# A change to a kernel

A Trainium2 kernel in raw Bass. Each change is traced through the code before it is run; then its result is given, and at the end why.

## The inputs

From the reference program:

~~~python
kernel_name = 'mk_gnn_preln_d4_gnn_r16_704b61'
~~~

The reference program's inputs, by name, type and shape:

~~~text
x: float32 [512, 512]
src: int32 [16384]
dst: int32 [16384]
edge_type_2: int32 [16384]
edge_weight: float32 [16384]
node_vec1: float32 [512, 1]
L0_gnn_W_gcn: float32 [2, 512, 512]
L0_gnn_b_gcn: float32 [2, 512]
L0_gnn_W_mlp: float32 [2, 512, 512]
L0_gnn_b_mlp: float32 [2, 512]
L1_gnn_f_w1: float32 [64, 16]
L1_gnn_f_b1: float32 [16]
L1_gnn_f_w2: float32 [16, 16]
L1_gnn_f_b2: float32 [16]
L1_gnn_s1_w: float32 [4, 16, 512]
L1_gnn_s1_b: float32 [4, 512]
L1_gnn_b1_w: float32 [4, 16, 512]
L1_gnn_b1_b: float32 [4, 512]
L1_gnn_wq: float32 [4, 512, 512]
L1_gnn_bq: float32 [4, 512]
L1_gnn_wk: float32 [4, 512, 512]
L1_gnn_bk: float32 [4, 512]
L1_gnn_wv: float32 [4, 512, 512]
L1_gnn_bv: float32 [4, 512]
L1_gnn_wo: float32 [4, 512, 512]
L1_gnn_bo: float32 [4, 512]
L1_gnn_s2_w: float32 [4, 16, 512]
L1_gnn_s2_b: float32 [4, 512]
L1_gnn_b2_w: float32 [4, 16, 512]
L1_gnn_b2_b: float32 [4, 512]
L1_gnn_m_w1: float32 [4, 512, 512]
L1_gnn_m_b1: float32 [4, 512]
L1_gnn_m_w2: float32 [4, 512, 512]
L1_gnn_m_b2: float32 [4, 512]
L2_gnn_W: float32 [512, 512]
L2_gnn_b: float32 [512]
L2_gnn_diffusion_weights: float32 [4]
L3_gnn_basis1: float32 [30, 512, 512]
L3_gnn_att1: float32 [2, 30]
L3_gnn_gate_w1: float32 [2, 512, 1]
L3_gnn_root1: float32 [512, 512]
L3_gnn_bias1: float32 [512]
L3_gnn_basis2: float32 [30, 512, 512]
L3_gnn_att2: float32 [2, 30]
L3_gnn_gate_w2: float32 [2, 512, 1]
L3_gnn_root2: float32 [512, 512]
L3_gnn_bias2: float32 [512]
~~~

## The kernel

This version passes the check below. Parts that the changes do not touch are left out, as marked.

~~~python
from contextlib import ExitStack
import concourse.bass as bass
from concourse import mybir
ALU = mybir.AluOpType
ACT = mybir.ActivationFunctionType
AX = mybir.AxisListType
F32 = mybir.dt.float32
F32R = mybir.dt.float32r
I32 = mybir.dt.int32
I16 = mybir.dt.int16
U8 = mybir.dt.uint8
P = 128
NODES = 512
D = 512
NT = NODES // P
KT = D // P
EDGES = 16384
ET = EDGES // P
BODY = 4
TURNS = ET // BODY
SLOTS = 2 * BODY
HALF = P // 2
# ... lines 23 to 26 left out
BITS = TURNS.bit_length()
WORDS = UNITS // WORD
SURE = TURNS
NEXT = SURE + 2 * WORD
# ... lines 31 to 36 stand in the diff
FREQS = 32
# ... lines 38 to 43 stand in the diff
GROUPS = 4
ROWS_IN_GROUP = STRIPS
RUN = GROUPS * ROWS_IN_GROUP
SET_ROWS = QUADS * RUN
# ... lines 48 to 61 left out
class Tiles:
    def __init__(self, names, base, banks=None):
        self.at = {n: j for j, n in enumerate(names)}
        self.base, self.n, self.banks = base, len(names), banks
        self.end = base + len(names)
    def bank(self, name):
        return self.banks[name] if self.banks else self.at[name] % RING
# ... lines 69 to 84 left out
def program(nc, x_d, src_d, dst_d, type_d, w_d, noise_d, l0, l1, l2, l3, out_d, mix_d, ct_d, x_s):
    top = ExitStack()
    with top:
        def sb(name, shape, dt=F32, ctx=top):
            return ctx.enter_context(nc.sbuf_tensor(name, shape, dt))
        def sem(name):
            return top.enter_context(nc.semaphore(name))
        pre = Tiles(["tab", "flag", "rank", "words"], 0, {"tab": 4, "flag": 5, "rank": 6, "words": 5})
        n0 = Tiles([("T", t) for t in range(4)] + ["vecs", "deg"] + [("V", m) for m in range(4)] + ["dinv", "z1", "c0"]
                   + [("Y", t) for t in range(4)] + ["z2"] + [("H", 0, t) for t in range(4)] + [("G", t) for t in range(4)]
                   + [("C", 0), ("C", 1), ("U", 0), ("C", 2), ("U", 1), ("C", 3), ("U", 2), ("U", 3)]
                   + [("H", 1, t) for t in range(4)], pre.end)
        n0.banks = {n: (j + 4) % RING for n, j in n0.at.items()}
        order1 = l1_order()
        n1 = Tiles(order1, n0.end)
# ... lines 100 to 111 left out
        hi1 = {n: j for j, n in enumerate(names1)}
# ... lines 113 to 119 left out
        ident = sb("ident", [P, P])
        ones = sb("ones", [P, P])
        sel = sb("sel", [P, 7, P], F32R)
# ... lines 123 to 139 left out
        rden = sb("rden", [P, 2, NT])
        dw = sb("dw", [P, STEPS + 1])
        rdw = sb("rdw", [P, STEPS, NT])
        gwh = sb("gwh", [P, 2, KT, 2], F32R)
# ... lines 144 to 149 stand in the diff
        place = sb("place", [P, 2])
        att = sb("att", [P, 2, 2])
        att_shift = sb("att_shift", [P, 2, WINDOW])
        quad = sb("quad", [P, QSLOTS, ROWS_IN_GROUP, D])
# ... lines 154 to 163 left out
        brow = sb("brow", [P, D], F32R, ctx=cg)
# ... lines 165 to 171 left out
        ec2 = ExitStack()
# ... lines 173 to 198 left out
        unit_hit = sb("unit_hit", [P, 4], F32R, ctx=ec2)
        unit_rank = sb("unit_rank", [P, 2], ctx=ec2)
        unit_first = sb("unit_first", [P, 2], ctx=ec2)
        unit_code = sb("unit_code", [P, 2], ctx=ec2)
# ... lines 203 to 209 stand in the diff
        noise = sb("noise", [2 * FREQS, NODES], ctx=ec2)
        rnd = sb("rnd", [2 * FREQS, NODES], ctx=ec2)
        freq = sb("freq", [2 * FREQS, 1], ctx=ec2)
# ... lines 213 to 231 left out
        both = sb("both", [P, NT, NODES], ctx=ec)
# ... lines 233 to 236 left out
        yp = sb("yp", [P, NT, D], ctx=c1)
        probs_of = [yp, x]
        yT_h = sb("yT_h", [P, KT, NODES], F32R, ctx=c1)
        yT_l = sb("yT_l", [P, KT, NODES], F32R, ctx=c1)
        vm_h = sb("vm_h", [P, NT, D], F32R, ctx=c1)
        vm_l = sb("vm_l", [P, NT, D], F32R, ctx=c1)
        qk_h = sb("qk_h", [P, 2, NODES], F32R, ctx=c1)
        qk_l = sb("qk_l", [P, 2, NODES], F32R, ctx=c1)
# ... lines 245 to 273 left out
        ring = top.enter_context(nc.psum_tensor("ring", [P, RING, 512], F32))
# ... lines 275 to 285 left out
        tile_ready = sem("tile_ready")
        tile_taken = sem("tile_taken")
        hi_ready = sem("hi_ready")
# ... lines 289 to 339 left out
        braw_loaded = sem("braw_loaded")
        brow_hi = sem("brow_hi")
        brow_ready = sem("brow_ready")
# ... lines 343 to 348 stand in the diff
        c_ready = sem("c_ready")
        gate_exp = sem("gate_exp")
        gate_step = sem("gate_step")
# ... lines 352 to 357 left out
        W2 = W1 + 6 * BLOCKS
        W3 = W2 + 1
        slot = lambda w: (w + 2) % 3
        def last_use(w):
            if w < W1:
                return n0.base + n0.at[(("V", 3), ("Y", 3), ("U", 3), ("H", 1, 3))[w]]
            if w < W2:
                i, j = divmod(w - W1, 6)
                return n1.base + i * PER + n1.at[(("v", "q", "k", "o", "M", "X")[j], 3)]
            if w == W2:
                return n2.base + n2.at[("A", 0, 3)]
            l, j = divmod(w - W3, 3)
            return n3.base + n3.at[("Z", l, j, 3) if j < 2 else ("R", l, 3)]
        def block_weight(i, j):
            return l1[("wv", "wq", "wk", "wo", "m_w1", "m_w2")[j]][bass.ds(i, 1)].rearrange("a (t p) n -> p (a t) n", p=P)
# ... lines 373 to 395 left out
        def _(sp):
# ... lines 397 to 405 left out
            for l in range(2):
                for r in range(2):
                    sp.dma_start(att[0:QUADS * BASES, l, r:r + 1], l3["att"][l][r].rearrange("(b a c) -> b a c", a=1, c=1).broadcast_to([BASES, QUADS, 1]),
# ... lines 409 to 413 left out
            def small(dst, src):
                sp.dma_start(dst, src, allow_slow_non_contiguous=True).then_inc(small_loaded, 16)
                n_small[0] += 1
            for l in range(2):
# ... lines 418 to 423 stand in the diff
                small(bias_raw[2 * j:2 * j + 2, :], v.broadcast_to([2, D]))
            small(noise[:], noise_d.rearrange("n a -> a n").broadcast_to([2 * FREQS, NODES]))
            small(fw1[:], l1["f_w1"])
            small(fb1[:], l1["f_b1"].rearrange("(c a) -> c a", a=1))
            for g in range(3):
                small(fw2[:, 32 * g:32 * g + COND], l1["f_w2"])
                small(cb[32 * g:32 * g + COND, :], l1["f_b2"].rearrange("(c a) -> c a", a=1))
            small(dw[:], l2["dw"].rearrange("(a d) -> a d", a=1).broadcast_to([P, STEPS + 1]))
            assert n_small[0] == SMALL
            def load_cond(b, n, ready):
                if ready is not None:
                    sp.wait_ge(cond_ready, ready)
                for k in range(2):
                    w_, b_ = l1[("s", "b")[k] + f"{n + 1}_w"], l1[("s", "b")[k] + f"{n + 1}_b"]
                    for g in range(3):
                        sp.dma_start(craw[32 * g:32 * g + COND, k, :],
                                     w_[bass.ds(b, 1)].rearrange("a c d -> (a c) d")).then_inc(cond_loaded, 16)
                    sp.dma_start(craw[96:98, k, :], b_[bass.ds(b, 1)].broadcast_to([2, D])).then_inc(cond_loaded, 16)
            sp.wait_ge(cond_clear, 1)
            load_cond(0, 0, None)
            def load_group(t, k):
# ... lines 445 to 451 left out
                src = l3["basis"][layer][:, bass.ds(base, SET_ROWS), :].rearrange("b (i x) n -> b i x n", i=QUADS)
                sp.dma_start(quad[0:QUADS * BASES, q, :, :], src[:, :, k * ROWS_IN_GROUP:(k + 1) * ROWS_IN_GROUP, :]
                             ).then_inc(quad_loaded[q], 16)
            def store_set(t):
                sp.wait_ge(set_taken, t + 2)
                layer, base = set_rows(t)
                for r in range(2):
                    rows_of = mix_d[layer, r, bass.ds(base, SET_ROWS), :].rearrange("(k c) n -> c k n", c=STRIPS)
                    for c in range(STRIPS):
# ... lines 461 to 467 stand in the diff
                if g < PASS_GROUPS:
                    load_pass_group(g // GROUPS, g % GROUPS)
                    if g == GROUPS + 2:
# ... lines 471 to 486 left out
            sp.wait_ge(tile_taken, n0.end)
            sp.dma_start(rows(x_s), x[:]).then_inc(x_stored, 16)
            def block_loads(i, nxt, last):
# ... lines 490 to 502 left out
                if last:
                    sp.wait_ge(tile_taken, n1.base + i * PER + n1.at[("PT", HEADS - 1, NT - 1)] + 1)
# ... lines 505 to 514 left out
            sp.wait_ge(tile_taken, n2.base)
# ... lines 516 to 523 left out
            for t in range(NT):
                sp.wait_ge(tile_taken, n3.base + n3.at[("R", 1, t)] + 1)
# ... lines 526 to 528 left out
        def _(pool):
# ... lines 530 to 607 left out
            for j in range(NT):
                pool.wait_ge(tile_taken, n0.base + n0.at[("C", j)] + 1)
# ... lines 610 to 612 left out
                g.tensor_tensor(d, d, ident[:], ALU.add).then_inc(adj_step, 1)
# ... lines 614 to 638 left out
        def _(act):
            a = nc.scalar
            def load_weight(s, source, freed=None):
                if freed is not None:
                    act.wait_ge(tile_ready, freed)
                act.dma_start(wraw[s][:], source).then_inc(weight_loaded[s], 16)
            def high_weight(s, turn_w):
                act.wait_ge(weight_loaded[s], turn_w * 16 + 16)
                a.activation(wh[s][:], wraw[s][:], ACT.Copy).then_inc(weight_hi, 1)
# ... lines 648 to 654 left out
            def take_set(t):
                act.wait_ge(set_stored, t * STORED + STORED)
                act.wait_ge(quad_used, t * GROUPS + GROUPS)
                a.activation(mixed[:], mix_ps[:], ACT.Copy).then_inc(set_taken, 1)
            def bank(T, name):
                return ring[:, T.bank(name), :]
            def high(T, base, name, out, func=ACT.Copy, **kw):
                act.wait_ge(tile_ready, base + (T.at[name] + 1))
                src = bank(T, name)
                if len(out.shape) == 3:
                    src = src.rearrange("p (a b) -> p a b", a=out.shape[1])
                a.activation(out, src, func, **kw).then_inc(hi_ready, 1)
# ... lines 667 to 672 left out
            a.activation(ones_r[:], ones[:], ACT.Copy).then_inc(ones_ready, 1)
            act.wait_ge(dst_loaded, 16)
            act.wait_ge(edges_loaded, 48)
            a.activation(efl[:], eint[:], ACT.Copy).then_inc(edges_cast, 1)
            act.wait_ge(tile_ready, pre.base + pre.at["tab"] + 1)
            a.activation(vals[:, :, 1].bitcast(F32R), ring[:, pre.bank("tab"), 3 * P:4 * P], ACT.Copy).then_inc(whi_ready, 1)
# ... lines 679 to 683 left out
            def distance(s, n, e, count):
                act.wait_ge(onehot_used, n + 1)
                a.activation(ohs[:, s, :], iota[:], ACT.Abs, bias=minus_srcT[:, e]).then_inc(distance_ready, count)
            def same_source(s, n, count):
                act.wait_ge(distance_ready, n + 1)
                a.activation(ohs[:, s, :], ohs[:, s, :].bitcast(F32), ACT.Relu, bias=1.0, scale=-1.0).then_inc(src_ready, count)
            def source_tiles(s, n, turn):
                counts = [ACT_OF[0] + 1] + [b - a for a, b in zip(ACT_OF, ACT_OF[1:])]
                at = lambda u: bass.ds(turn * BODY + u, 1)
# ... lines 693 to 697 left out
            def evict(m, r):
                c = slice(r * HALF, (r + 1) * HALF)
                a.activation(Araw[c, m, :], ring[HALF:P, 2 * r:2 * r + 1, :], ACT.Copy).then_inc(half_act, 1)
                a.activation(CT[1][c, m, :], ring[0:HALF, 2 * r + 1:2 * r + 2, :], ACT.Copy).then_inc(half_act, 1)
# ... lines 702 to 738 left out
            for t in range(NT):
                a.activation(xn0[:, t, :], x[:, t, :], ACT.Relu, bias=nmean[:, t:t + 1], scale=rstd[:, t:t + 1]).then_inc(h0_hi, 1)
# ... lines 741 to 754 left out
            act.wait_ge(tile_taken, n0.base + n0.at["z1"] + 1)
            a.activation(sil[0][:], sil[1][:], ACT.Exp, scale=-1.0).then_inc(emb_act, 1)
            for m in range(NT):
                act.wait_ge(deg_step, 7 + m)
                a.activation(An_h[:, m, :], Araw[:, m, :], ACT.Copy).then_inc(deg_act, 1)
# ... lines 760 to 766 left out
            def leak(l, t):
                act.wait_ge(tile_ready, n0.base + n0.at[("H", l, t)] + 1)
                if t >= 2 or l:
                    act.wait_ge(leaky_ready, 4 * l + t - 1)
                a.activation(slope[:, t % 2, :], bank(n0, ("H", l, t)), ACT.Copy, scale=0.01).then_inc(slope_ready, 1)
            for t in range(NT):
                leak(0, t)
                act.wait_ge(leaky_ready, t + 1)
                a.activation(hb_h[1][:, t, :], hv[:, t % 2, :], ACT.Copy).then_inc(hi_ready, 1)
            for m in range(KT):
                high(n0, n0.base, ("G", m), hb_h[0][:, m, :])
# ... lines 778 to 780 left out
            for m in range(KT):
                high(n0, n0.base, ("U", m), hb_h[1][:, m, :])
# ... lines 783 to 787 left out
            for t in range(NT):
                leak(1, t)
                act.wait_ge(adj_step, 2 * t + 2)
# ... lines 791 to 798 stand in the diff
                    source = weight_source(W1 + 6 * i + j) if last else block_weight(i + j // 6, j % 6)
                    load_weight(j % 3, source, freed)
                def after(name):
                    return b + (n1.at[name] + 1)
                def exps(h):
                    pr = probs_of[h % 2]
                    for j in range(NT):
                        act.wait_ge(tile_taken, after(("s", h, j)))
                        a.activation(pr[:, j, :], pr[:, j, :], ACT.Exp, bias=nmin[:, h % 2, j:j + 1], scale=-1.0,
                                     accum_out=rsum[:, h % 2, j:j + 1]).then_inc(exp_ready, 1)
                def norm_rows(s, t):
                    hi(("T" + s, t), yT_h[:, :, t * P:(t + 1) * P])
# ... lines 811 to 819 stand in the diff
                def probs_T(h):
                    for m in range(NT):
                        hi(("PT", h, m), PT_h[:, m, :])
                def mean_value(h):
                    hi(("PV", h), oT_h[:, h, :])
                def scale_probs(h):
                    act.wait_ge(rden_ready, i * (2 * HEADS) + (2 * h + 2))
                    pr = probs_of[h % 2]
                    for j in range(NT):
                        a.activation(pr[:, j, :], pr[:, j, :], ACT.Copy, scale=rden[:, h % 2, j:j + 1]).then_inc(probs_ready, 1)
# ... lines 830 to 865 left out
                mean_value(HEADS - 1)
                hwi(5)
                for r in range(NT):
# ... lines 869 to 875 stand in the diff
                hwi(6)
            with act.Fori(0, BLOCKS - 1) as i:
                block_highs(i, False)
            block_highs(BLOCKS - 1, True)
            lw(W3)
            lw(W3 + 1)
            for t in range(NT):
                high(n2, n2.base, ("T", t), y2T_h[:, :, t * P:(t + 1) * P])
            for t in range(NT):
                high(n2, n2.base, ("A", 0, t), cur_h[:, 0, t, :])
            lw(W3 + 2)
            take_set(SETS - 2)
            for k in range(1, STEPS):
                hw(W3 + k - 1)
                for t in range(NT):
                    high(n2, n2.base, ("A", k, t), cur_h[:, k % 2, t, :], ACT.Identity, scale=rinv[:, t:t + 1])
# ... lines 892 to 895 left out
            for r in range(2):
                a.activation(C_h[:, r, :, :], Cr[r][:], ACT.Copy).then_inc(c_hi, 1)
            for t in range(NT):
                high(n3, n3.base, ("T", t), hT_h[0][:, :, t * P:(t + 1) * P])
            for l in range(2):
                act.wait_ge(tile_ready, n3.base + n3.at[("g", l)] + 1)
                a.activation(ge[:], ring[:, n3.bank(("g", l)), 0:2 * NT], ACT.Exp, scale=-1.0).then_inc(gate_exp, 1)
# ... lines 903 to 918 left out
        def _(dve):
            v = nc.vector
            def f(ap):
                return ap.bitcast(F32)
            def bank(T, name):
                return ring[:, T.bank(name), :]
            def ready(T, base, name):
                dve.wait_ge(tile_ready, base + (T.at[name] + 1))
            def taken(T, base, name):
                dve.wait_ge(tile_taken, base + (T.at[name] + 1))
            def low(T, base, name, hi_count, out, hi, func=None, scalar=None):
                dve.wait_ge(hi_ready, hi_count + 1)
# ... lines 931 to 933 left out
                if func is None:
                    v.tensor_tensor(out, src, f(hi), ALU.subtract).then_inc(tile_taken, 1)
                else:
                    v.scalar_tensor_tensor(out, src, scalar, f(hi), func, ALU.subtract).then_inc(tile_taken, 1)
# ... lines 938 to 941 left out
            def norm_stats(src, t, n):
# ... lines 943 to 947 left out
                v.tensor_scalar(ve[:, t:t + 1], mv[:, t, 1:2], EPS, None, ALU.add).then_inc(ln_var, 1)
            def normalise(out, src, t, n):
                dve.wait_ge(ln_rstd, n + 1)
                v.tensor_scalar(out, src, mv[:, t, 0:1], rstd[:, t:t + 1], ALU.subtract, ALU.mult).then_inc(ln_xn, 1)
# ... lines 952 to 976 left out
            v.tensor_tensor(turn_hit[:], tile_hit[:].unsqueeze(2).broadcast_to([P, HALVES, TURNS]),
                            turn_of[:, 2, :].unsqueeze(1).broadcast_to([P, HALVES, TURNS]), ALU.mult).then_inc(table_ready, 1)
            v.tensor_copy(half_hit[:], tile_hit[:].unsqueeze(2).broadcast_to([P, HALVES, TURNS])).then_inc(table_ready, 1)
# ... lines 980 to 986 left out
            v.tensor_tensor(vals[:, :, 3], tab[:, 3 * P:4 * P], vals[:, :, 1], ALU.subtract).then_inc(tile_taken, 1)
# ... lines 988 to 992 left out
            v.scalar_tensor_tensor(unit_hit[:, 1:3], hits[:, 0:4:2], 1.0, unit_none[:], ALU.min, ALU.max).then_inc(tile_taken, 1)
            ready(pre, pre.base, "rank")
            rank = bank(pre, "rank")
            v.tensor_scalar(unit_rank[:], rank[:, 0:2], float(CENTRE + 1), None, ALU.subtract).then_inc(unit_step, 1)
            v.scalar_tensor_tensor(unit_first[:], rank[:, 2:4], 1.0, first_code[:], ALU.is_equal, ALU.mult).then_inc(tile_taken, 1)
            dve.wait_ge(unit_step, 4)
            for c in range(2):
                v.tensor_scalar(unit_at[:, c, :], iota[:, 0:UNITS], unit_rank[:, c:c + 1], f(unit_hit[:, c + 1:c + 2]), ALU.is_equal, ALU.mult)
                if c == 0:
                    taken(pre, pre.base, "rank")
                    v.tensor_scalar(unit_code[:], unit_first[:], turn_f[:], None, ALU.add).then_inc(unit_step, 1)
            dve.wait_ge(unit_step, 5)
            v.tensor_tensor(unit_codes[:], unit_code[:].unsqueeze(2).broadcast_to([P, 2, WORD]),
                            unit_scale[:].unsqueeze(1).broadcast_to([P, 2, WORD]), ALU.mult).then_inc(unit_step, 1)
            ready(pre, pre.base, "words")
            v.tensor_copy(words[:], bank(pre, "words")[0:1, 0:WORDS + 1]).then_inc(tile_taken, 1)
            dve.wait_ge(tile_taken, pre.end)
            dve.drain().then_inc(flags_ready, 1)
            def selectors():
                v.tensor_scalar(selv[:, 1, :, :], selv[:, 0, :, :], 0.0, None, ALU.is_ge).then_inc(sel_step, 1)
                dve.wait_ge(sel_step, 1)
                v.scalar_tensor_tensor(sel[:].rearrange("p a b -> p (a b)"), selv[:, 0, :, :].rearrange("p a b -> p (a b)"), 1.0,
# ... lines 1015 to 1017 left out
                v.tensor_scalar(minus_odd[:], rowno[:], -1.0, None, ALU.mult).then_inc(sel_step, 1)
                ready(n0, n0.base, "vecs")
                gates = bank(n0, "vecs")[:, 0:4 * KT].rearrange("p (l r k) -> p l k r", l=2, r=2)
# ... lines 1021 to 1026 stand in the diff
                taken(n0, n0.base, "vecs")
                dve.drain().then_inc(sel_step, 1)
            def bias_of_rows():
                ready(n0, n0.base, "c0")
                v.tensor_tensor(bias_raw[0:2, :], bias_raw[0:2, :], bank(n0, "c0")[0:2, :], ALU.add).then_inc(tile_taken, 1)
# ... lines 1032 to 1034 left out
                v.scalar_tensor_tensor(bias_rows[:], f(bias_rows[:]), minus_odd[:], bias_raw[:], ALU.mult, ALU.add).then_inc(sel_step, 1)
            def angles():
                dve.wait_ge(const_ready, 3)
                dve.wait_ge(small_loaded, 16 * SMALL)
                v.tensor_scalar(noise[:], noise[:], freq[:], 1.0 / PERIOD, ALU.mult, ALU.mult).then_inc(emb_step, 1)
                dve.wait_ge(emb_step, 1)
                v.tensor_scalar(noise[:], noise[:], quarter[:], None, ALU.add).then_inc(emb_step, 1)
                dve.wait_ge(emb_step, 2)
                v.tensor_scalar(rnd[:], noise[:], MAGIC, MAGIC, ALU.add, ALU.subtract).then_inc(emb_step, 1)
                dve.wait_ge(emb_step, 3)
                v.tensor_tensor(noise[:], noise[:], rnd[:], ALU.subtract).then_inc(emb_step, 1)
            def silu_argument():
                ready(n0, n0.base, "z1")
                v.tensor_scalar(sil[1][:], bank(n0, "z1")[0:COND, :], fb1[:], None, ALU.add).then_inc(tile_taken, 1)
            def silu():
                dve.wait_ge(emb_act, 2)
                v.tensor_scalar(sil[0][:], sil[0][:], 1.0, None, ALU.add).then_inc(emb_step, 1)
# ... lines 1052 to 1055 left out
            def stack_conditioning():
                xn_c = selv[:, 0, 0:NT, :].rearrange("p a b -> p (a b)")
                ready(n0, n0.base, "z2")
                v.tensor_scalar(xn_c, bank(n0, "z2"), cb[:], None, ALU.add).then_inc(tile_taken, 1)
# ... lines 1060 to 1062 left out
                v.scalar_tensor_tensor(stk[:], f(stk[:]), minus_low[:], xn_c, ALU.mult, ALU.add).then_inc(emb_step, 1)
            def split_cond(n, count):
# ... lines 1065 to 1067 left out
                v.scalar_tensor_tensor(cond[:, 2 * n:2 * n + 2, :], f(cond[:, 2 * n:2 * n + 2, :]), minus_loww[:], craw[:],
                                       ALU.mult, ALU.add).then_inc(cond_ready, 1)
# ... lines 1070 to 1073 left out
            def destination(half, s, e):
                at = iota[:, bass.ds(half * HALF, HALF)]
# ... lines 1076 to 1079 left out
            def evict(m, r, done):
# ... lines 1081 to 1083 left out
                v.tensor_tensor(Araw[c, m, :], ring[HALF:P, 2 * r + 1:2 * r + 2, :], Araw[c, m, :], ALU.add).then_inc(half_dve, 1)
# ... lines 1085 to 1126 left out
            v.tensor_scalar(ve[:], mv[:, :, 1], EPS, None, ALU.add).then_inc(ln_var, NT)
# ... lines 1128 to 1149 left out
            v.tensor_copy(dg[:, 0, :], bank(n0, "deg")[:, 0:2 * NT:2]).then_inc(tile_taken, 1)
# ... lines 1151 to 1155 left out
            for j in range(NT):
                v.tensor_scalar(diag[:, j, :], ident[:], dg[:, 3, j:j + 1], None, ALU.mult).then_inc(deg_step, 1)
# ... lines 1158 to 1160 left out
            v.tensor_copy(D2[:], bank(n0, "dinv")).then_inc(tile_taken, 1)
# ... lines 1162 to 1166 left out
            for m in range(NT):
                dve.wait_ge(deg_act, m + 1)
                v.tensor_tensor(An_l[:, m, :], Araw[:, m, :], f(An_h[:, m, :]), ALU.subtract).then_inc(deg_step, 1)
# ... lines 1170 to 1175 left out
            def counts(j):
# ... lines 1177 to 1181 left out
                v.tensor_tensor(both[:, j, :], C, Csum[:, j, :], ALU.add).then_inc(tile_taken, 1)
# ... lines 1183 to 1188 left out
            def leaky(l, t):
                dve.wait_ge(slope_ready, 4 * l + t + 1)
                v.tensor_tensor(hv[:, t % 2, :], bank(n0, ("H", l, t)), slope[:, t % 2, :], ALU.max).then_inc(leaky_ready, 1)
                dve.wait_ge(leaky_ready, 4 * l + t + 1)
            for t in range(NT):
                leaky(0, t)
                dve.wait_ge(hi_ready, hi0[("H", 0, t)] + 1)
                v.tensor_tensor(hb_l[1][:, t, :], hv[:, t % 2, :], f(hb_h[1][:, t, :]), ALU.subtract).then_inc(tile_taken, 1)
                v.tensor_tensor(CT[0][:, t, :], Csum[:, t, :], CT[1][:, t, :], ALU.subtract).then_inc(ct_ready, 1)
# ... lines 1198 to 1209 left out
            for t in range(NT):
                leaky(1, t)
                v.tensor_tensor(x[:, t, :], x[:, t, :], hv[:, t % 2, :], ALU.add).then_inc(tile_taken, 1)
                if t:
                    block_input(t - 1)
                else:
                    for j in range(NT):
                        dve.wait_ge(cnt_act, j + 1)
                        v.scalar_tensor_tensor(mask[:, j, :], ln_c[:, j, :], 1.0 / SCALE, mask[:, j, :], ALU.mult, ALU.add)
# ... lines 1219 to 1226 left out
            for k in range(STEPS):
                v.tensor_scalar(rdw[:, k, :], rinv[:], dw[:, k + 1:k + 2], None, ALU.mult).then_inc(l2_step, 1)
            with dve.Fori(0, BLOCKS) as i:
                b = i * PER + n1.base
# ... lines 1231 to 1236 stand in the diff
                def conditioned(s, t):
                    n = i * 8 + (8 + 4 * "ab".index(s) + t)
                    dve.wait_ge(ln_mv, n + 1)
                    ready(n1, b, ("S" + s, t))
                    v.scalar_tensor_tensor(yp[:, t, :], xl[:, t, :], mv[:, t, 0:1], bank(n1, ("S" + s, t)), ALU.subtract,
                                           ALU.mult).then_inc(tile_taken, 1)
                    dve.wait_ge(ln_rstd, n + 1)
                    taken(n1, b, ("S" + s, t))
                    ready(n1, b, ("B" + s, t))
                    v.scalar_tensor_tensor(yp[:, t, :], yp[:, t, :], rstd[:, t:t + 1], bank(n1, ("B" + s, t)), ALU.mult,
                                           ALU.add).then_inc(tile_taken, 1)
                def transposed(s, t):
                    c = slice(t * P, (t + 1) * P)
                    lo(("T" + s, t), yT_l[:, :, c], yT_h[:, :, c])
                def value(t):
                    lo(("v", t), vm_l[:, t, :], vm_h[:, t, :])
                def residual(name, t):
                    ready(n1, b, (name, t))
                    v.tensor_tensor(xl[:, t, :], xl[:, t, :], bank(n1, (name, t)), ALU.add).then_inc(tile_taken, 1)
                def masked(h):
                    if h == 1:
                        dve.wait_ge(x_stored, 16)
                    for j in range(NT):
                        ready(n1, b, ("s", h, j))
                        hold()
                        v.tensor_tensor_reduce(out=probs_of[h % 2][:, j, :], in0=bank(n1, ("s", h, j)), in1=mask[:, j, :],
                                               scale=-SCALE, scalar=3e38, op0=ALU.add, op1=ALU.min,
                                               accum_out=nmin[:, h % 2, j:j + 1]).then_inc(tile_taken, 1)
                def inverse_sums(h):
                    n = i * (2 * HEADS) + (2 * h + 1)
                    dve.wait_ge(exp_ready, i * 16 + (4 * h + 4))
                    v.reciprocal(rden[:, h % 2, :], rsum[:, h % 2, :]).then_inc(rden_ready, 1)
# ... lines 1269 to 1277 stand in the diff
                def mean_value(h):
                    lo(("PV", h), oT_l[:, h, :], oT_h[:, h, :])
# ... lines 1280 to 1286 stand in the diff
                conditioned("a", 2)
                transposed("a", 1)
                value(0)
# ... lines 1290 to 1323 left out
                        transposed("b", 0)
                        transposed("b", 1)
                    conditioned("b", t)
# ... lines 1327 to 1333 stand in the diff
                    stats_of(i * 8 + (16 + t), "X", t)
            dve.wait_ge(tile_taken, n2.base)
            dve.wait_ge(x_loaded, 32)
            for t in range(NT):
                v.tensor_tensor(x[:, t, :], x[:, t, :], xl[:, t, :], ALU.add).then_inc(l2_step, 1)
# ... lines 1339 to 1351 left out
            for t in range(NT):
                dve.wait_ge(hi_ready, hi2[("A", 0, t)] + 1)
                v.tensor_scalar(acc2[:, t, :], bank(n2, ("A", 0, t)), dw[:, 0:1], None, ALU.mult).then_inc(l2_step, 1)
                low(n2, n2.base, ("A", 0, t), hi2[("A", 0, t)], cur_l[:, 0, t, :], cur_h[:, 0, t, :])
            for k in range(1, STEPS + 1):
                for t in range(NT):
                    name = ("A", k, t)
                    if k < STEPS:
                        dve.wait_ge(hi_ready, hi2[name] + 1)
# ... lines 1361 to 1368 left out
                    else:
                        ins.then_inc(tile_taken, 1)
            for t in range(NT):
                taken(n2, n2.base, ("A", STEPS, t))
                v.scalar_tensor_tensor(x[:, t, :], acc2[:, t, :], 0.0, x[:, t, :], ALU.max, ALU.add).then_inc(l2_step, 1)
# ... lines 1374 to 1384 left out
            for r in range(2):
                dve.wait_ge(c_hi, r + 1)
                v.tensor_tensor(C_l[:, r, :, :], Cr[r][:], f(C_h[:, r, :, :]), ALU.subtract).then_inc(c_ready, 1)
            for l in range(2):
                dve.wait_ge(gate_exp, l + 1)
                v.tensor_scalar(gate[:], ge[:], 1.0, None, ALU.add).then_inc(tile_taken, 1)
# ... lines 1391 to 1398 left out
                for t in range(NT):
# ... lines 1400 to 1402 left out
                    else:
                        ready(n3, n3.base, name)
                        v.tensor_tensor(x[:, t, :], x[:, t, :], bank(n3, name), ALU.add).then_inc(tile_taken, 1)
        @block.tensor
        def _(pe):
            te = nc.tensor
            def begin(T, base, name):
                j = T.at[name]
                if j >= RING or not isinstance(base, int):
                    pe.wait_ge(tile_taken, base + (j - RING + 1))
                elif j == 0:
                    pe.wait_ge(tile_taken, base)
                return ring[:, T.bank(name), :]
            def taken(T, base, name):
                pe.wait_ge(tile_taken, base + (T.at[name] + 1))
# ... lines 1418 to 1421 left out
            def three(lh, ll, rh, rl):
                return [(lh, rh), (lh, rl), (ll, rh)]
            def cols(ap, k, m):
                return ap[:, k, m * P:(m + 1) * P]
            def bias_to_rows(j, rows_ap):
                return (sel[:, j, :], rows_ap[:])
            def bias_to_columns(j, rows_ap, m):
                return (rows_ap[:, m * P:(m + 1) * P], sel[:, j:j + 1, :].broadcast_to([P, NT, P]))
# ... lines 1430 to 1452 left out
            transposes(ring[:, pre.bank("tab"), :], [efl[:, 0, :], efl[:, 1, :], efl[:, 2, :], ewt[:]]).then_inc(tile_ready, 1)
# ... lines 1454 to 1464 left out
            last.then_inc(tile_ready, 1)
# ... lines 1466 to 1469 left out
            te.matmul(out[:, 2:4], upto_half[:], unit_hit[:, 1:3], start=True, stop=True).then_inc(tile_ready, 1)
# ... lines 1471 to 1477 left out
            last.then_inc(tile_ready, 1)
# ... lines 1479 to 1548 left out
            B = n0.base
            def tile0(name, pairs):
                multiply(begin(n0, B, name), pairs).then_inc(tile_ready, 1)
            def counts(j):
                transposes(begin(n0, B, ("C", j)), [cols(Csum, m, j) for m in range(NT)]).then_inc(tile_ready, 1)
            def products(lh, ll, m, rh, rl):
                return [p for k in range(KT) for p in three(cols(lh, k, m), cols(ll, k, m), rh[:, k, :], rl[:, k, :])]
            for t in range(NT):
# ... lines 1557 to 1563 stand in the diff
            pe.wait_ge(half_act, EVICTS * (HALVES + 1))
            pe.wait_ge(half_dve, EVICTS * (HALVES + 1))
            taken(n0, B, ("T", NT - 1))
            for m in range(KT):
                out = begin(n0, B, ("V", m))
                for k in range(KT):
                    te.matmul(out, cols(wh[s], k, m), hb_h[0][:, k, :], start=k == 0, stop=False)
                    te.matmul(out, cols(wh[s], k, m), hb_l[0][:, k, :], start=False, stop=False)
            out = begin(n0, B, "deg")
            for j in range(NT):
                last = multiply(out[:, 2 * j:2 * j + 2], [(cols(Araw, m, j), ones[:, 0:2]) for m in range(NT)])
            last.then_inc(tile_ready, 1)
            pe.wait_ge(weight_lo, 1)
            for m in range(KT):
                out = ring[:, n0.bank(("V", m)), :]
                for k in range(KT):
                    last = te.matmul(out, cols(wl[s], k, m), hb_h[0][:, k, :], start=False, stop=k == KT - 1)
                last.then_inc(tile_ready, 1)
            pe.wait_ge(deg_step, 2 + NT)
            out = begin(n0, B, "dinv")
            for j in range(NT):
                last = te.matmul(out[:, j * P:(j + 1) * P], ones[:], diag[:, j, :], start=True, stop=True)
            last.then_inc(tile_ready, 1)
            pe.wait_ge(emb_act, 1)
            te.matmul(begin(n0, B, "z1")[0:COND, :], fw1[:], rnd[:], start=True, stop=True).then_inc(tile_ready, 1)
# ... lines 1589 to 1592 left out
            multiply(begin(n0, B, "c0")[0:2, :], [p for k in range(KT) for p in three(bgh[:, k, :], bgl[:, k, :], wh[s][:, k, :], wl[s][:, k, :])]
                     ).then_inc(tile_ready, 1)
# ... lines 1595 to 1599 left out
            te.matmul(begin(n0, B, "z2"), fw2[:], sil[0][:], start=True, stop=True).then_inc(tile_ready, 1)
# ... lines 1601 to 1627 left out
            pe.wait_ge(tile_taken, n1.base)
            pe.wait_ge(emb_step, 9)
            def attention_block(i):
                b = i * PER + n1.base
# ... lines 1632 to 1634 left out
                def done(name):
                    taken(n1, b, name)
                def tile(name, pairs):
                    multiply(begin(n1, b, name), pairs).then_inc(tile_ready, 1)
                def condition(s, t):
# ... lines 1640 to 1642 left out
                    tile(("S" + s, t), [(stk[:, t * P:(t + 1) * P], cond[:, 2 * n, :])])
                    tile(("B" + s, t), [(stk[:, t * P:(t + 1) * P], cond[:, 2 * n + 1, :])])
                def transpose_rows(s, t):
                    done(("B" + s, t))
                    out = begin(n1, b, ("T" + s, t))
                    transposes(out, [cols(yp, t, k) for k in range(KT)]).then_inc(tile_ready, 1)
                def part(out, pairs, first=False, last=False):
                    for n, (l, r) in enumerate(pairs):
                        ins = te.matmul(out, l, r, start=first and n == 0, stop=last and n == len(pairs) - 1)
                    return ins
# ... lines 1653 to 1660 stand in the diff
                    out = begin(n1, b, ("v", t))
                    part(out, [p for k in range(KT) for p in three(cols(yT_h, k, t), cols(yT_l, k, t), w[0][:, k, :], w[1][:, k, :])],
                         first=True)
                    if t == 0:
# ... lines 1665 to 1674 stand in the diff
                        tile(("s", h, j), three(qk_h[:, 0, j * P:(j + 1) * P], qk_l[:, 0, j * P:(j + 1) * P], qk_h[:, 1, :], qk_l[:, 1, :]))
                def probs_T(h):
                    for m in range(NT):
                        if m == 0:
                            pe.wait_ge(probs_ready, i * 16 + (4 * h + 4))
                        out = begin(n1, b, ("PT", h, m))
                        transposes(out, [cols(probs_of[h % 2], j, m) for j in range(NT)]).then_inc(tile_ready, 1)
                def mean_value(h):
                    out = begin(n1, b, ("PV", h))
                    if h == 0:
                        done(("v", NT - 1))
                    for m in range(NT):
                        done(("PT", h, m))
                        last = part(out, three(cols(vm_h, m, h), cols(vm_l, m, h), PT_h[:, m, :], PT_l[:, m, :]),
                                    first=m == 0, last=m == NT - 1)
                    last.then_inc(tile_ready, 1)
# ... lines 1691 to 1698 stand in the diff
                def bank_of(name):
                    return ring[:, n1.bank(name), :]
                block_groups = list(range(BLOCK_SETS * GROUPS))
                def mix_in_block(count):
# ... lines 1703 to 1719 left out
                wq, wk = weight(1), (wh[2], wl[2])
# ... lines 1721 to 1748 left out
                for t in range(2):
                    part(outs[t], head(t, 3), last=True).then_inc(tile_ready, 1)
# ... lines 1751 to 1771 left out
                for t in range(NT):
# ... lines 1773 to 1778 left out
                    last.then_inc(tile_ready, 1)
# ... lines 1780 to 1782 left out
            B = n2.base
            mix_group(SETS - 2, 0)
            mix_group(SETS - 2, 1)
            for t in range(NT):
                pe.wait_ge(y_ready, t + 1)
                transposes(begin(n2, B, ("T", t)), [cols(y2, t, k) for k in range(KT)]).then_inc(tile_ready, 1)
# ... lines 1789 to 1791 left out
            for t in range(NT):
                taken(n2, B, ("T", t))
                multiply(begin(n2, B, ("A", 0, t)), [bias_to_rows(4, bias_rows)] + [p for k in range(KT) for p in
                         three(cols(y2T_h, k, t), cols(y2T_l, k, t), wh[s][:, k, :], wl[s][:, k, :])]).then_inc(tile_ready, 1)
            pe.wait_ge(l2_step, STEPS + NT + 1)
            for k in range(1, STEPS + 1):
# ... lines 1798 to 1800 left out
                for t in range(NT):
                    multiply(begin(n2, B, ("A", k, t)), [p for m in range(NT) for p in
                             ((cols(adj_r, m, t), cur_h[:, c, m, :]), (cols(adj_r, m, t), cur_l[:, c, m, :]))]).then_inc(tile_ready, 1)
            mix_group(SETS - 1, 2)
            mix_group(SETS - 1, 3)
            B = n3.base
            for t in range(NT):
                pe.wait_ge(y_ready, NT + t + 1)
                transposes(begin(n3, B, ("T", t)), [cols(y3, t, k) for k in range(KT)]).then_inc(tile_ready, 1)
            for l in range(2):
# ... lines 1811 to 1813 left out
                for t in range(NT):
                    last = multiply(out[:, 2 * t:2 * t + 2], [p for k in range(KT) for p in
                                    three(cols(h, k, t), cols(hl, k, t), gwh[:, l, k, :], gwl[:, l, k, :])])
                last.then_inc(tile_ready, 1)
                for r in range(2):
                    w = W3 + 3 * l + r
                    pe.wait_ge(weight_lo, w + 1)
                    for t in range(NT):
                        multiply(begin(n3, B, ("Z", l, r, t)), [p for k in range(KT) for p in
                                 three(cols(h, k, t), cols(hl, k, t), wh[slot(w)][:, k, :], wl[slot(w)][:, k, :])]).then_inc(tile_ready, 1)
# ... lines 1824 to 1827 left out
                taken(n3, B, ("Z", l, 1, NT - 1))
                for m in range(NT):
                    if l == 0:
                        pairs = [bias_to_columns(5, bias_rows, m)]
                        pairs += [p for k in range(KT) for p in three(cols(wrh, k, m), cols(wrl, k, m), h[:, k, :], hl[:, k, :])]
                        pairs += [p for r in range(2) for t in range(NT) for p in
                                  three(Z_h[:, r, t, m * P:(m + 1) * P], Z_l[:, r, t, m * P:(m + 1) * P], C_h[:, r, t, :], C_l[:, r, t, :])]
                    else:
                        pairs = [bias_to_rows(6, bias_rows)]
                        pairs += [p for k in range(KT) for p in three(cols(h, k, m), cols(hl, k, m), wrh[:, k, :], wrl[:, k, :])]
# ... lines 1838 to 1844 stand in the diff
_L2 = ["W", "b", "diffusion_weights"]
_L3 = [f"{n}{l}" for l in (1, 2) for n in ("basis", "att", "gate_w", "root", "bias")]
_INS = (["x", "src", "dst", "edge_type_2", "edge_weight", "node_vec1"] + [f"L0_gnn_{n}" for n in _L0]
        + [f"L1_gnn_{n}" for n in _L1] + [f"L2_gnn_{n}" for n in _L2] + [f"L3_gnn_{n}" for n in _L3])
def kernel(**inputs):
# ... lines 1850 to 1864 left out
    l1 = {n: d[f"L1_gnn_{n}"] for n in _L1}
    l2 = {"W": d["L2_gnn_W"], "b": d["L2_gnn_b"], "dw": d["L2_gnn_diffusion_weights"]}
    l3 = {n: [d[f"L3_gnn_{n}{l}"] for l in (1, 2)] for n in ("basis", "att", "gate_w", "root", "bias")}
# ... lines 1868 to 1870 left out
~~~

## The check

Each version is built for the chip and then run in the instruction-level simulator with its race detector on. The run must end, and the outputs must be finite and agree with the reference within bounds. A version can fail by a data race, a semaphore race, a deadlock, NaN or inf, wrong values, a read of memory that it has not written, or a refusal by the build. The simulator fills memory that was never written with NaN and refuses most reads of bytes that still belong to an earlier tile.

## Change 1, to the kernel above

~~~diff
--- before.py
+++ after.py
@@ -31,6 +31,7 @@
 ACT_OF = (1, 3)
 EVICTS = 2
 VECS = 5
+COLUMN_BIASES = ("bq", "bk", "m_b1")
 HEADS = 4
 DH = D // HEADS
 BLOCKS = 4
@@ -38,6 +39,7 @@
 PERIOD = 16
 COND = 16
 BASES = 30
+VEC_ROWS = (VECS + len(COLUMN_BIASES) * BLOCKS) * KT
 QUADS = 4
 STRIPS = 4
 STRIP = P // STRIPS
@@ -144,6 +146,7 @@
         gwl = sb("gwl", [P, 2, KT, 2], F32R)
         bgh = sb("bgh", [P, KT, 2], F32R)
         bgl = sb("bgl", [P, KT, 2], F32R)
+        bias_columns = sb("bias_columns", [P, len(COLUMN_BIASES), BLOCKS * KT])
         ge = sb("ge", [P, 2 * NT])
         gate = sb("gate", [P, 2 * NT])
         quadno = sb("quadno", [P, 1], I32)
@@ -203,7 +206,7 @@
         unit_codes = sb("unit_codes", [P, 2, WORD], F32R, ctx=ec2)
         unit_at = sb("unit_at", [P, 2, UNITS], F32R, ctx=ec2)
         words = sb("words", [1, WORDS + 1], I32, ctx=ec2)
-        vec_rows = sb("vec_rows", [VECS * KT, P], ctx=ec2)
+        vec_rows = sb("vec_rows", [VEC_ROWS, P], ctx=ec2)
         sb("unused", [P, 640], ctx=ec2)
         bias_raw = sb("bias_raw", [P, D], ctx=ec2)
         selv = sb("selv", [P, 2, 7, P], ctx=ec2)
@@ -343,6 +346,7 @@
         exp_ready = sem("exp_ready")
         rden_ready = sem("rden_ready")
         probs_ready = sem("probs_ready")
+        hidden_ready = sem("hidden_ready")
         y_ready = sem("y_ready")
         l2_step = sem("l2_step")
         c_hi = sem("c_hi")
@@ -418,6 +422,9 @@
                 for r in range(2):
                     small(vec_rows[(l * 2 + r) * KT:(l * 2 + r + 1) * KT, :], l3["gate_w"][l][r, :, 0].rearrange("(k p) -> k p", p=P))
             small(vec_rows[(VECS - 1) * KT:VECS * KT, :], l0["b_gcn"][0, :].rearrange("(k p) -> k p", p=P))
+            for j, name in enumerate(COLUMN_BIASES):
+                at = (VECS + j * BLOCKS) * KT
+                small(vec_rows[at:at + BLOCKS * KT, :], l1[name].rearrange("i (k p) -> (i k) p", p=P))
             vecs = [l0["b_mlp"][0:1], l0["b_gcn"][1:2], l0["b_mlp"][1:2]]
             vecs += [b.rearrange("(a d) -> a d", a=1) for b in (l2["b"], l3["bias"][0], l3["bias"][1])]
             for j, v in zip((0, 2, 3, 4, 5, 6), vecs):
@@ -461,7 +468,7 @@
                         part = c * STRIP + r * (STRIP // 2)
                         sp.dma_start(rows_of[c], mixed[part:part + STRIP // 2, :]).then_inc(set_stored, 16)
             def load_biases(i):
-                for j, name in enumerate(("bv", "bq", "bk", "bo", "m_b1", "m_b2")):
+                for j, name in ((0, "bv"), (3, "bo"), (5, "m_b2")):
                     sp.dma_start(braw[2 * j:2 * j + 2, :], l1[name][bass.ds(i, 1)].broadcast_to([2, D])
                                  ).then_inc(braw_loaded, 16)
             for g in range(GROUPS, EARLY_SETS * GROUPS):
@@ -791,8 +798,10 @@
                 a.activation(adj[:, t, :], both[:, t, :], ACT.Copy, accum_out=rowsum[:, 0, t:t + 1]).then_inc(row_sums, 1)
             def block_highs(i, last):
                 b = i * PER + n1.base
-                def hi(name, out, func=ACT.Copy):
-                    high(n1, b, name, out, func)
+                def hi(name, out, func=ACT.Copy, **kw):
+                    high(n1, b, name, out, func, **kw)
+                def column_bias(j, k):
+                    return bias_columns[:, j, bass.ds(i * KT + k, 1)]
                 def hwi(j):
                     high_weight(j % 3, i * 2 + (W1 + j) // 3)
                 def lwi(j, freed):
@@ -811,9 +820,9 @@
                 def value(t):
                     hi(("v", t), vm_h[:, t, :])
                 def query(h):
-                    hi(("q", h), qk_h[:, 0, :])
+                    hi(("q", h), qk_h[:, 0, :], ACT.Identity, bias=column_bias(0, h))
                 def key(h):
-                    hi(("k", h), qk_h[:, 1, :])
+                    hi(("k", h), qk_h[:, 1, :], ACT.Identity, bias=column_bias(1, h))
                 def query_key(h):
                     query(h)
                     key(h)
@@ -869,7 +878,7 @@
                     norm_rows("b", r)
                 lwi(6, after(("o", NT - 1)))
                 for m in range(KT):
-                    hi(("M", m), vm_h[:, m, :], ACT.Relu)
+                    hi(("M", m), vm_h[:, m, :], ACT.Relu, bias=column_bias(2, m))
                 if not last:
                     lwi(7, after(("M", KT - 1)))
                 take_set(t + 1)
@@ -1021,6 +1030,7 @@
                 bias = bank(n0, "vecs")[:, 4 * KT:5 * KT].unsqueeze(2).broadcast_to([P, KT, 2])
                 v.tensor_copy(gwh[:], gates).then_inc(sel_step, 1)
                 v.tensor_copy(bgh[:], bias).then_inc(sel_step, 1)
+                v.tensor_copy(bias_columns[:], bank(n0, "vecs")[:, VECS * KT:VEC_ROWS].rearrange("p (j n) -> p j n", j=len(COLUMN_BIASES)))
                 dve.wait_ge(sel_step, 6)
                 v.tensor_tensor(gwl[:], gates, f(gwh[:]), ALU.subtract).then_inc(sel_step, 1)
                 v.tensor_tensor(bgl[:], bias, f(bgh[:]), ALU.subtract).then_inc(tile_taken, 1)
@@ -1231,6 +1241,14 @@
                 hb = i * PERH + HI1
                 def lo(name, out, hi, **kw):
                     low(n1, b, name, hb + hi1[name], out, hi, **kw)
+                def column_bias(j, k):
+                    return bias_columns[:, j, bass.ds(i * KT + k, 1)]
+                def hidden(m):
+                    ready(n1, b, ("M", m))
+                    v.tensor_scalar(yp[:, m, :], bank(n1, ("M", m)), column_bias(2, m), 0.0, ALU.add, ALU.max).then_inc(hidden_ready, 1)
+                    dve.wait_ge(hidden_ready, i * KT + (m + 1))
+                    dve.wait_ge(hi_ready, hb + hi1[("M", m)] + 1)
+                    v.tensor_tensor(vm_l[:, m, :], yp[:, m, :], f(vm_h[:, m, :]), ALU.subtract).then_inc(tile_taken, 1)
                 def stats_of(n, name, t):
                     taken(n1, b, (name, t))
                     norm_stats(xl[:, t, :], t, n)
@@ -1269,9 +1287,9 @@
                     dve.wait_ge(rden_ready, n)
                     v.tensor_tensor(rden[:, h % 2, :], rden[:, h % 2, :], hasedge[:], ALU.mult).then_inc(rden_ready, 1)
                 def query(h):
-                    lo(("q", h), qk_l[:, 0, :], qk_h[:, 0, :])
+                    lo(("q", h), qk_l[:, 0, :], qk_h[:, 0, :], func=ALU.add, scalar=column_bias(0, h))
                 def key(h):
-                    lo(("k", h), qk_l[:, 1, :], qk_h[:, 1, :])
+                    lo(("k", h), qk_l[:, 1, :], qk_h[:, 1, :], func=ALU.add, scalar=column_bias(1, h))
                 def probs_T(h):
                     for m in range(NT):
                         lo(("PT", h, m), PT_l[:, m, :], PT_h[:, m, :])
@@ -1280,7 +1298,7 @@
                 conditioned("a", 0)
                 conditioned("a", 1)
                 transposed("a", 0)
-                dve.wait_ge(braw_loaded, i * 96 + 96)
+                dve.wait_ge(braw_loaded, i * 48 + 48)
                 v.tensor_copy(brow[:], braw[:]).then_inc(brow_hi, 1)
                 dve.wait_ge(brow_hi, i + 1)
                 v.scalar_tensor_tensor(brow[:], f(brow[:]), minus_odd[:], braw[:], ALU.mult, ALU.add).then_inc(brow_ready, 1)
@@ -1327,7 +1345,7 @@
                 for t in range(2, NT):
                     transposed("b", t)
                 for m in range(KT):
-                    lo(("M", m), vm_l[:, m, :], vm_h[:, m, :], func=ALU.max, scalar=0.0)
+                    hidden(m)
                 split_cond(1, i * 2 + 3)
                 for t in range(NT):
                     residual("X", t)
@@ -1557,7 +1575,7 @@
                 pe.wait_ge(h0_hi, t + 1)
                 transposes(begin(n0, B, ("T", t)), [cols(xn0, t, k) for k in range(KT)]).then_inc(tile_ready, 1)
             pe.wait_ge(small_loaded, 16 * SMALL)
-            te.transpose(begin(n0, B, "vecs")[:, 0:VECS * KT], vec_rows[:], ident[0:VECS * KT, 0:VECS * KT]).then_inc(tile_ready, 1)
+            te.transpose(begin(n0, B, "vecs")[:, 0:VEC_ROWS], vec_rows[:], ident[0:VEC_ROWS, 0:VEC_ROWS]).then_inc(tile_ready, 1)
             mix_groups(1)
             s = slot(0)
             pe.wait_ge(weight_hi, 1)
@@ -1653,8 +1671,8 @@
                 def rows_product(name, t, lh, ll, w, bias):
                     tile((name, t), [bias_to_rows(bias, brow)] + [p for k in range(KT) for p in
                          three(cols(lh, k, t), cols(ll, k, t), w[0][:, k, :], w[1][:, k, :])])
-                def columns_product(name, m, w, rh, rl, bias):
-                    tile((name, m), [bias_to_columns(bias, brow, m)] + [p for k in range(KT) for p in
+                def columns_product(name, m, w, rh, rl):
+                    tile((name, m), [p for k in range(KT) for p in
                          three(cols(w[0], k, m), cols(w[1], k, m), rh[:, k, :], rl[:, k, :])])
                 def value(t, w):
                     done(("Ta", t))
@@ -1665,10 +1683,10 @@
                         pe.wait_ge(brow_ready, i + 1)
                     part(out, [bias_to_rows(0, brow)], last=True).then_inc(tile_ready, 1)
                 def query_key(h):
-                    columns_product("q", h, wq, yT_h, yT_l, 1)
+                    columns_product("q", h, wq, yT_h, yT_l)
                     if h == 0:
                         weight(2)
-                    columns_product("k", h, wk, yT_h, yT_l, 2)
+                    columns_product("k", h, wk, yT_h, yT_l)
                 def scores(h):
                     done(("k", h))
                     for j in range(NT):
@@ -1691,8 +1709,7 @@
                 def hidden(m, half, w):
                     out = begin(n1, b, ("M", m)) if half == 0 else bank_of(("M", m))
                     c = slice(half * NODES // 2, (half + 1) * NODES // 2)
-                    pairs = [(brow[:, m * P:(m + 1) * P], sel[:, 4:5, :].broadcast_to([P, NT // 2, P]))]
-                    pairs += [p for k in range(KT) for p in three(cols(w[0], k, m), cols(w[1], k, m), yT_h[:, k, c], yT_l[:, k, c])]
+                    pairs = [p for k in range(KT) for p in three(cols(w[0], k, m), cols(w[1], k, m), yT_h[:, k, c], yT_l[:, k, c])]
                     ins = part(out[:, c], pairs, first=True, last=True)
                     if half:
                         ins.then_inc(tile_ready, 1)
@@ -1838,7 +1855,7 @@
                         pairs += [p for r in range(2) for t in range(NT) for p in
                                   three(C_h[:, r, t, m * P:(m + 1) * P], C_l[:, r, t, m * P:(m + 1) * P], Z_h[:, r, t, :], Z_l[:, r, t, :])]
                     multiply(begin(n3, B, ("R", l, m)), pairs).then_inc(tile_ready, 1)
-SMALL = 4 + 1 + 6 + 1 + 2 + 6 + 1
+SMALL = 4 + 1 + len(COLUMN_BIASES) + 6 + 1 + 2 + 6 + 1
 _L0 = ["W_gcn", "b_gcn", "W_mlp", "b_mlp"]
 _L1 = ["f_w1", "f_b1", "f_w2", "f_b2", "s1_w", "s1_b", "b1_w", "b1_b", "wq", "bq", "wk", "bk", "wv", "bv", "wo", "bo",
        "s2_w", "s2_b", "b2_w", "b2_b", "m_w1", "m_b1", "m_w2", "m_b2"]
~~~

### Trace

**Step 1. Hunks in order.**
- Constants: `COLUMN_BIASES` has 3 names, `VEC_ROWS = (5 + 3*4)*4 = 68`.
- New SBUF `bias_columns` [P, 3, 16] F32, 192 bytes per partition. `vec_rows` grows from 20 to 68 partitions.
- New semaphore `hidden_ready`.
- SP: three more `small` loads into `vec_rows`. `load_biases` drops from six DMAs to three.
- ACT: `hi` passes keywords, and q, k and M take `bias=column_bias(...)`.
- DVE: copy into `bias_columns`; `query`/`key` use `func=ALU.add`; new `hidden(m)` replaces `lo(("M", m), ...)`; the `braw_loaded` wait becomes `i * 48 + 48`.
- PE: the transpose is 68 wide. The bias matmul leaves q, k and M.
- `SMALL` gains 3.

**Step 2. Small loads.** Calls: 4 gates, 1 `b_gcn`, 3 columns, 6 vectors, 1 noise, 2 for `fw1`/`fb1`, 6 in the g loop, 1 `dw`, total 24. `SMALL = 4+1+3+6+1+2+6+1 = 24`, so the assert holds and waits of `16 * SMALL` still mean all loads. Destinations: `at` = 20, 36, 52, each 16 rows, ending at 68. Together with rows 0:16 for gates and 16:20 for `b_gcn`, every row is written. The source `i (k p) -> (i k) p` is [16, 128].

**Step 3. Transpose.** The input is [68, 128], the identity [68, 68], the output [128, 68] in one bank: 272 bytes of 2048. Column `20 + 16j + 4i + k`, partition p, holds bias j of block i at element 128k + p. The copy reads 20:68, 48 columns, as (3, 16). `column_bias(j, k)` reads index `i*4 + k`: block 0 head 0 gives 0, block 2 head 1 gives 9, block 3 head 3 gives 15. The indices agree.

**Step 4. Release and visibility of `bias_columns`.** The copy carries no increment. Could PE retake bank "vecs" first? The copy stands ahead of the `bgl` subtract that carries `tile_taken`, and the Trainium skill (TensorE page) states that DVE's queue is strict FIFO; `dve.drain().then_inc(sel_step, 1)` follows. ACT reads `bias_columns` only after a n1 tile is ready, and PE builds those after `pe.wait_ge(tile_taken, n1.base)`. The order is carried across.

**Step 5. The biases that left `braw`.** Three DMAs of 16 give 48 per block: block 0 waits 48, block 3 waits 192. Rows 2:6 and 8:10 of `braw` are no longer loaded, while `brow` is copied whole and multiplied by `sel`. Are those rows initialised? The fill of `braw` is in lines left out. Its 12 bias rows never covered all the rows consumed by a full-height `sel[:, j, :]` contraction, so a fill of the rest must exist, but its extent is not visible. A small risk remains. `bias_to_rows(0, brow)` still stands behind `brow_ready`.

**Step 6. q and k.** ACT computes Identity(x + b) from PSUM into F32R. A register-offset bias pointer is already used in `bias=minus_srcT[:, e]`. DVE's `low` gives (src + b) - hi, one PSUM tensor input plus a pointer scalar in SBUF. `low` begins with `dve.wait_ge(hi_ready, hi_count + 1)`, so DVE enters the bank after ACT has finished. The values and the bank order both hold.

**Step 7. `yp` as scratch in `hidden(m)`.** Could PE still read `yp`? Its last PE readers are the "Tb" transposes, issued before the M matmuls that carry `tile_ready`. Matmuls complete in program order, so `tile_ready` for M0 covers them. The ACT writers of `probs_of[0]` finished before PT of the even heads. The same-engine read-after-write is guarded: the write increments `hidden_ready`, and the wait is `i*KT + m + 1`, thus 1 for block 0 m 0, 10 for block 2 m 1, 16 at the end. The next block's `conditioned("a", 0)` rewrites `yp` behind these in DVE order, and after DVE's own `tile_taken` waits for the "X" tiles. No data hazard lies in `yp`.

**Step 8. The M bank itself.** The DVE lines are:
`ready(n1, b, ("M", m))`
`v.tensor_scalar(yp[:, m, :], bank(n1, ("M", m)), ...)`
and only afterwards `dve.wait_ge(hi_ready, hb + hi1[("M", m)] + 1)`. ACT in `high` does `act.wait_ge(tile_ready, ...)` and then the Relu from the same `bank(T, name)`. Does anything order the two reads?

For m = 0, DVE's last needed `hi_ready` is that of ("Tb", 3), before ACT's M0. Both engines then wait for the same `tile_ready` value and start together over all 128 partitions and 512 columns. For m = 1, DVE has waited for hi of M0, and ACT goes on to M1 when that tile is ready; again both depend only on M1's `tile_ready`. For m = 3 the same holds. `tile_taken` comes later and orders PE's reuse, not these two reads. `hidden_ready` is waited on by DVE alone.

The removed `lo(("M", m), ...)` placed the `hi_ready` wait before the PSUM read. The new form moves it behind.

**Step 9. Is a read against a read a fault?** The Trainium skill (PSUM page) says that two engines on one bank and quadrant at once raise `PSUM_COLLISION`, ScalarE-read with VectorE-read included, with wrong data for the readers. The printed kernel respects this where data alone would not need it: `acc2[:, t, :]` from bank ("A", 0, t) is preceded by `dve.wait_ge(hi_ready, hi2[("A", 0, t)] + 1)`, though it does not read `cur_h`. `leaky` likewise waits for `slope_ready` before its bank read. So the M read is the unordered pair.

**Step 10. PE and the rest.** `hidden` on PE still starts each half with `first=True` on disjoint columns; half 0 is complete when half 1 clears the bits, so values hold. Arithmetic of M: hi = Relu(x + b), lo = max(x + b, 0) - hi, correct. Added space is 192 bytes; the total cannot be formed.

**Step 11. Weighing.** Values, counts and shapes trace clean. The certain fault is in block 0, tile ("M", 0): ACT and DVE read one PSUM bank with nothing between them, at every m and every block. The uninitialised-row question rests on unseen lines and ranks below. The forecast is a PSUM bank conflict reported as a race.

Verdict before the run: it fails with a data race (chance of passing: 12 in 100).

### Result

The version failed with a data race.

~~~text
PsumBankConflict: PSUM bank conflict (core 0): DVE READ(ring) and the earlier Activation READ(ring) both use PSUM bank 6, partitions 0-31, and nothing orders them: the earlier instruction is Activation instruction #325 and engine DVE is only synchronized with Activation instructions through #323.
Prior Instruction I-2960 : ACT Activation out=[dt.float32r@vm_h_set:[[2048, 128], [1, 512]]] in=[dt.float32@ring_set+3072:[[3584, 128], [1, 512]], dt.float32@bias_columns_set:R[Activation_tmp_2958][[48, 128], [1, 1]], 1, 0] func=ActivationFunctionType.Relu  update:S[hi_ready]++1
Current Instruction I-5959 : DVE TensorScalarPtr out=[dt.float32@yp_set:[[2048, 128], [1, 512]]] in=[dt.float32@ring_set+3072:[[3584, 128], [1, 512]], dt.float32@bias_columns_set:R[DVE_tmp_5964][[48, 128], [1, 1]], 0] op0=AluOpType.add reverse0=False op1=AluOpType.max reverse1=False apply_transpose=False is_tensor_scalar_addr=False is_scalar_tensor_tensor=False is_tensor_tensor_scan=False negate_second_output=False  update:S[hidden_ready]++1
~~~

## Trying a fix

Step 8 found it: Activation's Relu, instruction #325, and DVE's TensorScalarPtr both read bank 6 (`ring_set+3072`), while DVE is ordered only through Activation #323. The `hi_ready` wait must precede DVE's PSUM read; waiting there keeps the bias arithmetic.

~~~diff
--- before.py
+++ after.py
@@ -1246,7 +1246,7 @@
                 def hidden(m):
                     ready(n1, b, ("M", m))
+                    dve.wait_ge(hi_ready, hb + hi1[("M", m)] + 1)
                     v.tensor_scalar(yp[:, m, :], bank(n1, ("M", m)), column_bias(2, m), 0.0, ALU.add, ALU.max).then_inc(hidden_ready, 1)
                     dve.wait_ge(hidden_ready, i * KT + (m + 1))
-                    dve.wait_ge(hi_ready, hb + hi1[("M", m)] + 1)
                     v.tensor_tensor(vm_l[:, m, :], yp[:, m, :], f(vm_h[:, m, :]), ALU.subtract).then_inc(tile_taken, 1)
                 def stats_of(n, name, t):
~~~

DVE now enters bank ("M", m) only after the Relu that reads it has completed. The `hidden_ready` wait still guards `yp` before the subtract and its `tile_taken`, so PE's reuse stays ordered after both reads. ACT does not wait on DVE within the tile, so no cycle arises. Remaining risks are the unloaded `braw` rows, whose fill stands in left-out lines, and anything in later blocks that the early stop hid. Chance of passing: 88 in 100.

The patched version passed the check.

The pass confirms that the moved wait orders the two reads of each M bank in the simulator; the patched version was not run on a chip. It cures the fault and keeps the whole change. `ready` is now implied by the `hi_ready` wait but harmless. "must precede" is too strong: ACT waiting for DVE's read would also order the pair. The forecast's `braw` fill rested on left-out lines.

## Why change 1 failed

The rule is on the Trainium skill's PSUM page: ScalarE and VectorE reads of one bank and quadrant at once raise `PSUM_COLLISION`, mostly with wrong data. Before the change, `lo(("M", m), ...)` reached `low`, whose `hi_ready` wait stands before its PSUM read. A chip would be exposed whenever the reads overlap, and both start from one `tile_ready`.

The trace in hindsight. Step 8 decided it, by placing the `hi_ready` wait after the PSUM read; step 9 supplied the rule for two reads. One example in step 9 is wrong: `leaky` reads `slope[:, t % 2, :]`, so its data does need the `slope_ready` wait. The `acc2` example holds and is enough for the point. The recounts hold: 24 small loads, 68 rows, 48 copied columns, `hidden_ready` values 1, 10 and 16.

Step 5 rested on a left-out fill of `braw`. The patched version still leaves rows 2:6 and 8:10 unloaded and passes, which settles that doubt in the simulator. Step 10 assumed the order of the two PE halves, and step 7 that of the "Tb" transposes before the M products; those calls are left out. "At every m and every block" follows from the code; the message shows one pair.

To carry over. When an instruction that reads PSUM is split or replaced, check that each new access to PSUM is still ordered, in either direction, against every other engine's access to the same bank and quadrant, even if both accesses are reads.
